# A change to a kernel

A Trainium2 kernel in Tile. Each change is traced through the code before it is run; then its result is given, and at the end why.

## The inputs

The reference program's inputs, by name, type and shape:

~~~text
x: float32 [128, 128, 2048]
itok_B_0_15: int32 [128]
itok_B_8_3872: int32 [128]
L0_cond_weights: float32 [16, 128, 128]
L1_cond_log_dt: float32 [128]
L1_cond_C: float32 [128, 64, 2]
L1_cond_log_A_real: float32 [128, 64]
L1_cond_A_imag: float32 [128, 64]
L1_cond_D: float32 [128]
~~~

## The kernel

This version passes the check below. Lines that stand in the diff are not repeated here, as marked.

~~~python
# ... lines 1 to 5 stand in the diff
from concourse.masks import make_identity
F32 = mybir.dt.float32
FR = mybir.dt.float32r
I32 = mybir.dt.int32
U8 = mybir.dt.uint8
AF = mybir.ActivationFunctionType
ALU = mybir.AluOpType
PSUM = bass.MemoryType.PSUM
DRAM = bass.MemoryType.DRAM
P = 128
NB = 128
T = 2048
SEGS = (4, 4)
# ... lines 19 to 27 stand in the diff
LOG2E = 1.4426950408889634
LN2_HI = 0.693359375
LN2_LO = -2.12194440e-4
def _inv2pi():
    v = 1.0 / (2.0 * math.pi)
    c1 = math.floor(v * 2**14) / 2**14
    c2 = math.floor((v - c1) * 2**26) / 2**26
    return c1, c2, v - c1 - c2
C1, C2, C3 = _inv2pi()
def _body(ctx, tc, x, cond, lens, w0, log_dt, cmat, log_ar, a_im, dvec, out):
    nc = tc.nc
    H = P
    const = ctx.enter_context(tc.tile_pool(name="const", bufs=1))
    dram = ctx.enter_context(tc.tile_pool(name="dram", bufs=1, space=DRAM))
    ps_y = ctx.enter_context(tc.tile_pool(name="ps_y", bufs=1, space=PSUM))
    ps_u = ctx.enter_context(tc.tile_pool(name="ps_u", bufs=2, space=PSUM))
    ps_a = ctx.enter_context(tc.tile_pool(name="ps_a", bufs=4, space=PSUM))
# ... lines 45 to 65 stand in the diff
        return pin(nc.sync.dma_start(*args))
    def mm(*args, **kw):
# ... lines 68 to 73 stand in the diff
            self.nch = 2 * SEGS[s]
            self.bs = P // self.nch
            self.ng = NB // self.bs
            self.banks = self.nch // 4
            self.xb = 8 // self.nch
            self.n = NB * self.banks
            self.at = 0
            self.fetched = 0
            self.xi, self.wb = {}, {}
            self.stage = None
        def fetch(self):
            s, b0 = self.s, self.fetched * self.xb
            if b0 >= NB:
                return
            assert self.fetched <= (self.at // self.banks) // self.xb + 2
            self.fetched += 1
            ts = self.nch * P
            xi = xin_pool.tile([P, self.xb, ts], F32, tag="xi", name=f"xi{s}_{b0}")
            dma(xi, x[b0 : b0 + self.xb, :, SEG0[s] : SEG0[s] + ts].rearrange("b c t -> c b t"))
# ... lines 93 to 102 stand in the diff
            g, bi = divmod(b, self.bs)
            if bi == 0 and half == 0:
                self.stage = self.pools[g % len(self.pools)].tile([P, H, self.nch, self.bs], F32, tag="stage", name=f"stage{self.s}_{g}")
            while self.fetched <= b // self.xb + ahead and self.fetched * self.xb < NB:
                self.fetch()
            ps = ps_a.tile([P, 4, P], F32, tag="aux", name=f"l0_{self.s}_{b}_{half}")
# ... lines 109 to 115 stand in the diff
    stores = []
    def store():
        if stores:
            s, g, stage, k = stores.pop(0)
            q = H // NPIECE
            hs = slice(k * q, (k + 1) * q)
            dma(
                xt_d[s][hs, :, g, :].rearrange("h t n -> t h n"),
                stage[:, hs].rearrange("p h c b -> p h (c b)"),
# ... lines 125 to 146 stand in the diff
        lnf = small("lnf", NB)
        v.tensor_copy(lnf, lni)
        ti = small("ti", T // P, I32)
        nc.gpsimd.iota(ti, [[P, T // P]], base=0, channel_multiplier=1)
        tf = small("tf", T // P)
        v.tensor_copy(tf, ti)
        for s in range(NSEG):
# ... lines 154 to 163 stand in the diff
        cc = small("cc", 2 * NST)
        nc.sync.dma_start(cc, cmat.rearrange("h n r -> h (n r)"))
        la = small("la")
        nc.sync.dma_start(la, log_ar)
        ai = small("ai")
        nc.sync.dma_start(ai, a_im)
        def exp_parts(xv, w, tag):
            n, r, u = (pool.tile([P, 16 * NST], F32, tag="b4", bufs=6, name=f"e{k}_{tag}")[:, :w] for k in range(3))
            v.tensor_scalar(r, xv, -87.0, 88.0, ALU.max, ALU.min)
            v.tensor_scalar(n, r, LOG2E, MAGIC, ALU.mult, ALU.add)
            v.tensor_scalar(n, n, -MAGIC, None, ALU.add)
            v.scalar_tensor_tensor(r, n, -LN2_HI, r, ALU.mult, ALU.add)
            v.scalar_tensor_tensor(r, n, -LN2_LO, r, ALU.mult, ALU.add)
            v.tensor_scalar(u, r, 1.0 / 5040, None, ALU.mult)
            for k in (720, 120, 24, 6, 2):
                v.scalar_tensor_tensor(u, u, 1.0 / k, r, ALU.add, ALU.mult)
            v.scalar_tensor_tensor(r, u, 1.0, r, ALU.add, ALU.mult)
            sc = pool.tile([P, 16 * NST], I32, tag="b4", bufs=6, name=f"i_{tag}")
            v.tensor_scalar(sc[:, :w], n, 127.0, 8388608.0, ALU.add, ALU.mult)
            return r, sc[:, :w].bitcast(F32)
        def rnd(dst, src, grid=1.0):
            v.tensor_scalar(dst, src, MAGIC * grid, None, ALU.add)
            v.tensor_scalar(dst, dst, -MAGIC * grid, None, ALU.add)
        dt = small("dt", 1)
        p_, s_ = exp_parts(ldt, 1, "dt")
        v.scalar_tensor_tensor(dt, p_, 1.0, s_, ALU.add, ALU.mult)
        ea = small("ea")
        p_, s_ = exp_parts(la, NST, "la")
        v.scalar_tensor_tensor(ea, p_, 1.0, s_, ALU.add, ALU.mult)
        re = small("re")
        v.tensor_scalar(re, ea, dt[:, 0:1], -1.0, ALU.mult, ALU.mult)
        th = small("th")
        v.tensor_scalar(th, ai, dt[:, 0:1], None, ALU.mult)
        yield
        th1r = small("th1", NST, FR)
        v.tensor_copy(th1r, th)
        th1 = th1r.bitcast(F32)
        th2 = small("th2")
        v.tensor_sub(th2, th, th1)
        a0 = small("a0")
        a1 = small("a1")
        a2 = small("a2")
        fhi = small("fhi")
        flo = small("flo")
        v.tensor_scalar(a0, th1, C1, None, ALU.mult)
        rnd(a1, a0)
        v.tensor_sub(a0, a0, a1)
        v.tensor_scalar(a1, th2, C1, None, ALU.mult)
        v.scalar_tensor_tensor(a1, th1, C2, a1, ALU.mult, ALU.add)
        v.tensor_scalar(a2, th2, C2, None, ALU.mult)
        v.scalar_tensor_tensor(a2, th, C3, a2, ALU.mult, ALU.add)
        v.tensor_add(fhi, a0, a1)
        rnd(fhi, fhi, 2.0**-12)
        v.tensor_sub(a0, a0, fhi)
        v.tensor_add(a0, a0, a1)
        v.tensor_add(flo, a0, a2)
        yield
        NP9 = 9 * NST
        ang = pool.tile([P, 2, NP9], F32, tag="ang", name="ang")
        g = ang[:, 0, :]
        q = ang[:, 1, :]
        for k in range(9):
            v.tensor_scalar(g[:, k * NST : (k + 1) * NST], fhi, float(2**k), None, ALU.mult)
        rnd(q, g)
        v.tensor_sub(g, g, q)
        for k in range(9):
            gk = g[:, k * NST : (k + 1) * NST]
            v.scalar_tensor_tensor(gk, flo, float(2**k), gk, ALU.mult, ALU.add)
        rnd(q, g)
        v.tensor_sub(g, g, q)
        v.tensor_scalar(q, g, 0.25, None, ALU.add)
        tmp = pool.tile([P, 16 * NST], F32, tag="b4", bufs=6, name="tmp9")[:, :NP9]
        rnd(tmp, q)
        v.tensor_sub(q, q, tmp)
        v.tensor_scalar(ang, ang, 2.0 * math.pi, None, ALU.mult)
        v.tensor_scalar(ang, ang, -3.1415925, 3.1415925, ALU.max, ALU.min)
        yield
        sh = small("sh")
        nc.scalar.activation(sh, g[:, :NST], AF.Sin, scale=0.5)
        nc.scalar.activation(ang, ang, AF.Sin)
        sn, cs = g, q
        rem = pool.tile([P, 16 * NST], F32, tag="b4", bufs=6, name="rem")[:, :NP9]
        for k in range(9):
            v.tensor_scalar(rem[:, k * NST : (k + 1) * NST], re, float(2**k), None, ALU.mult)
        p_, s_ = exp_parts(rem, NP9, "mag")
        er = small("er")
        v.tensor_scalar(a0, s_[:, :NST], -1.0, None, ALU.add)
        v.tensor_mul(a1, p_[:, :NST], s_[:, :NST])
        v.tensor_add(a0, a0, a1)
        v.tensor_mul(a0, a0, cs[:, :NST])
        v.tensor_mul(a1, sh, sh)
        v.scalar_tensor_tensor(er, a1, -2.0, a0, ALU.mult, ALU.add)
        v.scalar_tensor_tensor(rem, p_, 1.0, s_, ALU.add, ALU.mult)
        v.tensor_mul(sn, sn, rem)
        v.tensor_mul(cs, cs, rem)
        yield
        def pw(k):
            return cs[:, k * NST : (k + 1) * NST], sn[:, k * NST : (k + 1) * NST]
# ... lines 262 to 275 stand in the diff
        v.tensor_mul(csr, ni, ai)
        v.tensor_mul(a0, nr, ea)
        v.tensor_sub(csr, csr, a0)
        v.tensor_mul(csi, ni, ea)
        v.tensor_mul(a0, nr, ai)
        v.tensor_add(csi, csi, a0)
        v.tensor_scalar(csi, csi, -1.0, None, ALU.mult)
        v.reciprocal(a1, den)
        v.tensor_mul(csr, csr, a1)
        v.tensor_mul(csi, csi, a1)
        yield
        def cmul(o_r, o_i, x_r, x_i, y_r, y_i, t):
            v.tensor_mul(o_r, x_r, y_r)
            v.tensor_mul(t, x_i, y_i)
            v.tensor_sub(o_r, o_r, t)
            v.tensor_mul(o_i, x_r, y_i)
            v.tensor_mul(t, x_i, y_r)
            v.tensor_add(o_i, o_i, t)
# ... lines 294 to 306 stand in the diff
            v.tensor_copy(o_r[:, 1, :], b_r)
            v.tensor_copy(o_i[:, 1, :], b_i)
            for lev in range(1, 4):
                n = 2**lev
                b_r, b_i = (a[:, None, :].to_broadcast([P, n, NST]) for a in pw(k0 + lev))
                cmul(o_r[:, n : 2 * n, :], o_i[:, n : 2 * n, :], o_r[:, :n, :], o_i[:, :n, :],
                     b_r, b_i, ctmp[:, :n, :])
        powers(gr, gi, 0)
        yield
        powers(hr, hi, 4)
        yield
# ... lines 318 to 324 stand in the diff
                for k in range(4):
                    nc.tensor.transpose(pt[:, k, :], asm[:, k].rearrange("p n r -> p (n r)"), ident)
                nc.scalar.copy(tab[:, :, qd * 4 : qd * 4 + 4].rearrange("p h k -> p k h"), pt)
                yield tab
            if idx is not None:
                nc.sync.dma_start(
                    tab_d[:, :, idx, :].rearrange("g p n -> p g n"),
                    tab.rearrange("p (g h) k -> p g (h k)", h=HG),
                )
        def run_table(holder, *args):
            for tab in emit_table(*args):
                holder[0] = tab
                yield
        hold = [None]
        yield from run_table(hold, 4, ((hr, 2.0), (hi, -2.0)), "a1c")
        a1c = hold[0]
        cmul16((zr, zi), (gr, gi), (csr, csi))
        yield
        yield from run_table(hold, None, ((zr, 1.0), (zi, 1.0)), "cg")
        cg = hold[0]
        zt = pool.tile([P, 127], F32, tag="zt", name="zt")
        v.memset(zt, 0.0)
        nc.sync.dma_start(kp_d[:, 0:127], zt)
        d1 = pool.tile([1, H], F32, tag="d1", name="d1")
        nc.sync.dma_start(d1, dvec.rearrange("(o h) -> o h", o=1))
        v.tensor_scalar(d1, d1, 1.0, None, ALU.add)
        for q4 in range(4):
            kp = ps_u.tile([16, 32, 16], F32, tag="u", name=f"kp{q4}")
            hq = slice(q4 * 32, q4 * 32 + 32)
# ... lines 354 to 360 stand in the diff
            yield
        cmul16((zr, zi), (hr, hi), (cpr, cpi))
        yield
        yield from run_table(hold, 0, ((gr, 1.0), (gr, 1.0)), "gr")
        yield from run_table(hold, 1, ((gi, 1.0), (gi, 1.0)), "gi")
# ... lines 366 to 376 stand in the diff
        nc.scalar.copy(lr, pt[:, 0, :])
        nc.scalar.copy(li, pt[:, 1, :])
        yield
    stage_pool = ctx.enter_context(tc.tile_pool(name="stage", bufs=1))
    with ExitStack() as st:
        stage_pool0 = st.enter_context(tc.tile_pool(name="stage0", bufs=1))
        prep_pool = st.enter_context(tc.tile_pool(name="prep", bufs=1))
        tab_pool = st.enter_context(tc.tile_pool(name="tabp", bufs=2))
        gen = prep(prep_pool, tab_pool)
        next(gen)
        first = First(0, (stage_pool0, stage_pool))
        done = False
        for k in range(first.n):
            first.unit()
            store()
            if k % PACE == 0 and not done and next(gen, 0) == 0:
                done = True
        for _ in gen:
            pass
        for _ in range(2):
            store()
    with ExitStack() as st:
        xs_pool = st.enter_context(tc.tile_pool(name="xs", bufs=3))
        s_pool = st.enter_context(tc.tile_pool(name="st", bufs=2))
        xr_pool = st.enter_context(tc.tile_pool(name="xr", bufs=3))
        o_pool = st.enter_context(tc.tile_pool(name="o", bufs=2))
        w_pool = st.enter_context(tc.tile_pool(name="wts", bufs=2))
        g_pool = st.enter_context(tc.tile_pool(name="gen", bufs=1))
        units = [(s, h) for s in range(NSEG) for h in range(H)]
        U = {}
        def w_load(s, h0):
            if s == 0 and h0 % HG == 0:
# ... lines 409 to 445 stand in the diff
            pb = ps_a.tile([P, 2, 2, P], F32, tag="aux", name=f"pb{s}_{h0}")
            for k in range(2):
                for half in range(2):
                    tr(pb[:, k, half, :], bt[:, k, half * 8 : half * 8 + 8, :].rearrange("p i j -> p (i j)"), ident)
# ... lines 450 to 469 stand in the diff
            nch = 2 * SEGS[s]
            xr = xr_pool.tile([P, nch, P], F32, tag="xr", name=f"xr{s}_{h}")
            dma(xr, xt_d[s][h])
            U[(*u, "xr")] = xr
        def carry_load(u):
            s, h = u
            sr = s_pool.tile([P, SEGS[s], NB], F32, tag="sr", bufs=3, name=f"sr{s}_{h}")
            if s > 0:
                dma(sr[:, 0, :], car_d[s - 1][h])
            U[(*u, "sr")] = sr
        def split(u):
            s, h = u
            m = SEGS[s]
            bs = P // (2 * m)
# ... lines 484 to 490 stand in the diff
            xh = xs_pool.tile([P, 2, m * NB], FR, tag="xh", name=f"xh{s}_{h}")
# ... lines 492 to 499 stand in the diff
            xp, xh, xl = U[(*u, "x")]
            pu = ps_u.tile([P, SEGS[u[0]], NB], F32, tag="u", name=f"u{u[0]}_{u[1]}")
            puf = pu.rearrange("p c b -> p (c b)")
            ops = [(w["bh"], xh), (w["bh"], xl), (w["bl"], xh)]
            k = 0
            for r in range(2):
                for a, b in ops:
                    mm(puf, a[:, r, :], b[:, r, :], start=k == 0, stop=k == 5, skip_group_check=True)
                    k += 1
            U[(*u, "u")] = pu
        def chain(u, k):
            s, h = u
# ... lines 512 to 528 stand in the diff
            if co is not None:
                dma(car_d[s][h], co)
        def ssplit(u):
            s, h = u
            m = SEGS[s]
            sr = U[(*u, "sr")]
# ... lines 535 to 542 stand in the diff
            xp, xh, xl = U[(*u, "x")]
            if part == 0:
                U[(*u, "y")] = tuple(
                    ps_y.tile([P, SEGS[u[0]], NB], F32, tag=f"y{r}", name=f"y{r}_{u[0]}_{u[1]}") for r in range(2)
                )
            dst, c, r, start = ((0, 0, 0, True), (1, 1, 0, True), (1, 0, 1, False))[part]
            d = U[(*u, "y")][dst].rearrange("p c b -> p (c b)")
            for k, (a, b) in enumerate(((w["th"], xh), (w["th"], xl), (w["tl"], xh))):
                mm(d, a[:, c * P : (c + 1) * P], b[:, r, :], start=start and k == 0, stop=False, skip_group_check=True)
        def cmm(u, par):
            w = U[(*u, "w")]
            sh, sl, k0 = U[(*u, "s")]
            d = U[(*u, "y")][par][:, k0:].rearrange("p c b -> p (c b)")
            for k, (a, b) in enumerate(((w["ch"], sh), (w["ch"], sl), (w["cl"], sh))):
                mm(d, a[:, par * P : (par + 1) * P], b[:, k0:].rearrange("p c b -> p (c b)"),
# ... lines 558 to 564 stand in the diff
            if part >= nch // 2:
                return
            xp = U[(*u, "x")][0]
            if part == 0:
                U[(*u, "o")] = o_pool.tile([P, nch, P], F32, tag="o", name=f"o{s}_{h}")
            if part % 2 == 0:
                U[(*u, "z")] = ps_a.tile([P, 4, P], F32, tag="aux", name=f"z{s}_{h}_{part}")
            o, z = U[(*u, "o")], U[(*u, "z")]
            for k in range(2):
# ... lines 574 to 580 stand in the diff
            dma(out[:, h, SEG0[s] : SEG0[s] + 2 * P * SEGS[s]], o.rearrange("p c t -> p (c t)"))
            for key in ("w", "x", "u", "sr", "s", "y", "o", "z"):
                U.pop((*u, key), None)
        n = len(units)
        def at(i, f, *args):
            if 0 <= i < n:
                f(units[i], *args)
        def pair(i, f):
            if 0 <= i < n and units[i][1] % 2 == 0:
                f(*units[i])
# ... lines 591 to 608 stand in the diff
            s, h = u
            if h == 0 and s + 1 < NSEG:
                first = First(s + 1, (stage_pool,))
                period = (H - 8) // first.ng
            todo = 0
            if first is not None:
                g, ph = divmod(h, period)
                if g < first.ng:
                    nf = FILL[s]
                    np_ = period - nf
                    if ph < np_:
                        want = NPIECE - (NPIECE * (ph + 1)) // np_
                        while len(stores) > want:
                            store()
                        if ph == np_ - 1:
                            while first.fetched * first.xb < min(NB, first.at // first.banks + 3 * first.xb):
                                first.fetch()
                    else:
                        ph -= np_
                        todo = (32 * (ph + 1)) // nf - (32 * ph) // nf
                else:
                    store()
                    store()
            else:
                store()
                store()
            def l0(left):
                nonlocal todo
                want = (todo_all * left) // 7
                while todo > want:
                    first.unit()
# ... lines 640 to 656 stand in the diff
            l0(4)
            at(i, tmm, 2)
            at(i - 1, outz, 2)
            l0(3)
            at(i, cmm, 0)
            at(i, merge, 0)
            at(i + 1, chain, 2)
            at(i - 1, outz, 3)
            l0(2)
            at(i, cmm, 1)
# ... lines 667 to 681 stand in the diff
def kernel(**inputs):
    import numpy as np
    import concourse.bacc as bacc
    from concourse.bass_utils import run_bass_kernel_spmd
    nc = bacc.Bacc("TRN2", target_bir_lowering=False, num_devices=1)
    arrays, args = {}, []
    for name in _INS:
        a = np.ascontiguousarray(inputs[name])
        arrays[f"in_{name}"] = a
        args.append(nc.dram_tensor(f"in_{name}", a.shape, mybir.dt.from_np(a.dtype), kind="ExternalInput").ap())
    args.append(nc.dram_tensor("out_0", (NB, P, T), F32, kind="ExternalOutput").ap())
    with ExitStack() as es:
        tc = es.enter_context(tile.TileContext(nc))
        with ExitStack() as ctx:
            _body(ctx, tc, *args)
    r = run_bass_kernel_spmd(nc, [arrays], core_ids=[0])
    return r.results[0]["out_0"]
~~~

## The check

Each version is built for the chip and then run in the instruction-level simulator with its race detector on. The run must end, and the outputs must be finite and agree with the reference within bounds. A version can fail by a data race, a semaphore race, a deadlock, NaN or inf, wrong values, a read of memory that it has not written, or a refusal by the build. The simulator fills memory that was never written with NaN and refuses most reads of bytes that still belong to an earlier tile. Tile gives a tile its slot at its first write; tiles of one tag take their slots in the order in which the code first writes them, while other ready work may be reordered; a deadlock over slots is found when the kernel is built.

## Change 1, to the kernel above

~~~diff
--- before.py
+++ after.py
@@ -1,5 +1,5 @@
 import math
-from contextlib import ExitStack
+from contextlib import ExitStack, nullcontext
 import concourse.bass as bass
 import concourse.tile as tile
 from concourse import mybir
@@ -19,9 +19,13 @@
 NSEG = len(SEGS)
 HG = 8
 NPIECE = 16
+NREP = 32
 FILL = (4, 4)
 PRIO = 200
 PACE = 4
+GEN1 = 5
+PINS = "av"
+SWAP = [k ^ 1 for k in range(32)]
 NST = 64
 SEG0 = [2 * P * sum(SEGS[:k]) for k in range(NSEG)]
 MAGIC = 12582912.0
@@ -45,21 +49,21 @@
     xin_pool = ctx.enter_context(tc.tile_pool(name="xin", bufs=3))
     wb_pool = ctx.enter_context(tc.tile_pool(name="wb", bufs=4))
     xt_d = [dram.tile([H, P, n, P], F32, name=f"xt{s}") for s, n in enumerate(2 * m for m in SEGS)]
-    wp_d = dram.tile([16 * P, P], F32, name="wp_d")
     kp_d = dram.tile([H, 383], F32, name="kp_d")
-    rep_d = [dram.tile([P, HG, 383], F32, name=f"rep{g}") for g in range(H // HG)]
+    rep_d = [dram.tile([NREP, HG, 383], F32, name=f"rep{g}") for g in range(H // HG)]
     tab_d = dram.tile([H // HG, P, 6, HG * 16], F32, name="tab_d")
     car_d = [dram.tile([H, P, NB], F32, name=f"car{s}") for s in range(NSEG - 1)]
     ident = const.tile([P, P], F32, name="ident")
     make_identity(nc, ident)
-    rotm = const.tile([P, P], F32, name="rotm")
     lr = const.tile([P, H], F32, name="lr")
     li = const.tile([P, H], F32, name="li")
     mask = [const.tile([P, 2, m, NB], U8, name=f"mask{s}") for s, m in enumerate(SEGS)]
-    gidx = const.tile([P, NB], I32, name="gidx")
+    gidx = const.tile([1, NB], I32, name="gidx")
+    wsb = const.tile([P, 16, P], F32, name="wsb")
     def bcast(src, n):
         return bass.AP(tensor=src.tensor, offset=src.offset, ap=[[0, P], [1, n]])
     pinned = [False]
+    picks = []
     def pin(ins):
         return tc.keep_in_program_order(ins) if pinned[0] else ins
     def dma(*args):
@@ -68,6 +72,14 @@
         return pin(nc.tensor.matmul(*args, **kw))
     def tr(*args):
         return pin(nc.tensor.transpose(*args))
+    def acopy(*args):
+        return pina(nc.scalar.copy(*args))
+    def vec(op, *args):
+        return pinv(getattr(nc.vector, op)(*args))
+    def pina(ins):
+        return tc.keep_in_program_order(ins) if pinned[0] and "a" in PINS else ins
+    def pinv(ins):
+        return tc.keep_in_program_order(ins) if pinned[0] and "v" in PINS else ins
     class First:
         def __init__(self, s, pools):
             self.s, self.pools = s, pools
@@ -93,10 +105,11 @@
             for k in range(self.xb):
                 b = b0 + k
                 wb = wb_pool.tile([P, P], F32, tag="wb", name=f"wb{s}_{b}")
-                nc.gpsimd.indirect_dma_start(
-                    out=wb[:, :], out_offset=None, in_=wp_d[:, :],
-                    in_offset=bass.IndirectOffsetOnAxis(ap=gidx[:, b : b + 1], axis=0),
-                )
+                with tc.issue_after(picks[-4].ins) if len(picks) >= 4 else nullcontext():
+                    at = nc.gpsimd.value_load(gidx[0:1, b : b + 1], min_val=0, max_val=15 * P)
+                    picks.append(
+                        pin(nc.gpsimd.tensor_copy(wb, wsb.rearrange("p k d -> p (k d)")[:, bass.ds(at, P)]))
+                    )
                 self.xi[b], self.wb[b] = xi[:, k], wb
         def unit(self, ahead=2):
             b, half = divmod(self.at, self.banks)
@@ -109,7 +122,7 @@
             for k in range(4):
                 c = half * 4 + k
                 mm(ps[:, k, :], self.xi[b][:, c * P : (c + 1) * P], self.wb[b], start=True, stop=True)
-            nc.scalar.copy(self.stage[:, :, half * 4 : half * 4 + 4, bi].rearrange("p d c -> p c d"), ps)
+            acopy(self.stage[:, :, half * 4 : half * 4 + 4, bi].rearrange("p d c -> p c d"), ps)
             self.at += 1
             if bi == self.bs - 1 and half == self.banks - 1:
                 stores.extend((self.s, g, self.stage, k) for k in range(NPIECE))
@@ -125,22 +138,12 @@
             )
     def prep(pool, tabp):
         v = nc.vector
-        def small(name, w=NST, dt=F32):
-            return pool.tile([P, w], dt, tag=name, name=name)
-        ci = small("ci", NB, I32)
-        nc.sync.dma_start(ci, bcast(cond, NB))
-        cf = small("cf", NB)
-        v.tensor_copy(cf, ci)
-        pi = small("pi", 1, I32)
-        nc.gpsimd.iota(pi, [[0, 1]], base=0, channel_multiplier=1)
-        pf = small("pf", 1)
-        v.tensor_copy(pf, pi)
-        v.tensor_scalar(cf, cf, 128.0, pf[:, 0:1], ALU.mult, ALU.add)
-        v.tensor_copy(gidx, cf)
-        wt = tabp.tile([P, 16, P], F32, tag="tab", name="wt")
-        nc.sync.dma_start(wt, w0.rearrange("k c d -> c k d"))
-        v.tensor_tensor(wt, wt, ident[:, None, :].to_broadcast([P, 16, P]), ALU.add)
-        nc.sync.dma_start(wp_d.rearrange("(k c) d -> c k d", c=P), wt)
+        def small(name, w=NST, dt=F32, tag=None):
+            return pool.tile([P, w], dt, tag=tag or name, name=name)
+        nc.sync.dma_start(wsb, w0.rearrange("k c d -> c k d"))
+        v.tensor_tensor(wsb, wsb, ident[:, None, :].to_broadcast([P, 16, P]), ALU.add)
+        nc.sync.dma_start(gidx, cond.rearrange("(o b) -> o b", o=1))
+        v.tensor_scalar(gidx, gidx, P, None, ALU.mult)
         yield
         lni = small("ci2", NB, I32)
         nc.sync.dma_start(lni, bcast(lens, NB))
@@ -154,10 +157,6 @@
             for c in range(2 * SEGS[s]):
                 k = SEG0[s] // P + c
                 v.tensor_scalar(mask[s][:, c % 2, c // 2, :], lnf, tf[:, k : k + 1], None, ALU.is_gt)
-        idp = ident.rearrange("p (n r) -> p n r", r=2)
-        rop = rotm.rearrange("p (n r) -> p n r", r=2)
-        v.tensor_copy(rop[:, :, 1], idp[:, :, 0])
-        v.tensor_scalar(rop[:, :, 0], idp[:, :, 1], -1.0, None, ALU.mult)
         yield
         ldt = small("ldt", 1)
         nc.sync.dma_start(ldt, log_dt.rearrange("(h o) -> h o", o=1))
@@ -262,14 +261,17 @@
         ccv = cc.rearrange("p (n r) -> p n r", r=2)
         c0, c1 = ccv[:, :, 0], ccv[:, :, 1]
         ei = pw(0)[1]
-        nr, ni, csr, csi, cpr, cpi = (small(n) for n in ("nr", "ni", "csr", "csi", "cpr", "cpi"))
+        nr, ni, csr, csi, cpr = (
+            small(n, tag=t) for n, t in (("nr", "th"), ("ni", "th2"), ("csr", "flo"), ("csi", "la"), ("cpr", "re"))
+        )
+        cpi = small("cpi")
         v.tensor_mul(nr, c0, er)
         v.tensor_mul(a0, c1, ei)
         v.tensor_sub(nr, nr, a0)
         v.tensor_mul(ni, c0, ei)
         v.tensor_mul(a0, c1, er)
         v.tensor_add(ni, ni, a0)
-        den = small("den")
+        den = small("den", tag="fhi")
         v.tensor_mul(den, ea, ea)
         v.tensor_mul(a0, ai, ai)
         v.tensor_add(den, den, a0)
@@ -294,13 +296,16 @@
         l1r, l1i = pw(0)
         cmul(cpr, cpi, csr, csi, l1r, l1i, a0)
         gr, gi, hr, hi, zr, zi = (pool.tile([P, 16, NST], F32, tag="b4", bufs=6, name=f"pw{k}") for k in range(6))
-        ctmp = pool.tile([P, 8, NST], F32, tag="ctmp", name="ctmp")
+        def scratch():
+            return pool.tile([P, 8, NST], F32, tag="t2", name="ctmp")
         def cmul16(o, x, y):
             y = [a[:, None, :].to_broadcast([P, 8, NST]) for a in y]
+            ctmp = scratch()
             for k in range(2):
                 c = slice(8 * k, 8 * k + 8)
                 cmul(o[0][:, c], o[1][:, c], x[0][:, c], x[1][:, c], *y, ctmp)
         def powers(o_r, o_i, k0):
+            ctmp = scratch()
             v.memset(o_r[:, 0, :], 1.0)
             v.memset(o_i[:, 0, :], 0.0)
             b_r, b_i = pw(k0)
@@ -318,7 +323,7 @@
         def emit_table(idx, rows, name):
             tab = tabp.tile([P, H, 16], F32, tag="tab", name=f"tab_{name}")
             for qd in range(4):
-                asm = pool.tile([P, 4, NST, 2], F32, tag="asm", name=f"asm_{name}_{qd}")
+                asm = pool.tile([P, 4, NST, 2], F32, tag="t2", name=f"asm_{name}_{qd}")
                 for r, (src, f) in enumerate(rows):
                     v.tensor_scalar(asm[:, :, :, r], src[:, qd * 4 : qd * 4 + 4, :], f, None, ALU.mult)
                 pt = ps_y.tile([P, 4, H], F32, tag=f"y{qd % 2}", name=f"pt_{name}_{qd}")
@@ -354,7 +359,7 @@
             for k in range(32):
                 h = q4 * 32 + k
                 nc.tensor.matmul(kp[:, k, :], a1c[:, h, :], cg[:, h, :], start=True, stop=True)
-            ksb = pool.tile([16, 32, 16], F32, tag="ksb", name=f"ksb{q4}")
+            ksb = pool.tile([16, 32, 16], F32, tag="t2", name=f"ksb{q4}")
             nc.scalar.copy(ksb, kp)
             v.tensor_add(ksb[0:1, :, 0], ksb[0:1, :, 0], d1[:, hq])
             nc.sync.dma_start(kp_d[hq, 127:383].rearrange("h (i j) -> i h j", j=16), ksb)
@@ -366,11 +371,11 @@
         yield from run_table(hold, 2, ((zr, 1.0), (zi, 1.0)), "a1b")
         yield from run_table(hold, 3, ((zi, -1.0), (zr, 1.0)), "a2b")
         yield from run_table(hold, 5, ((hi, -2.0), (hr, -2.0)), "a2c")
-        asm = pool.tile([P, 4, NST, 2], F32, tag="asm", name="asm_l")
+        asm = pool.tile([P, 4, NST, 2], F32, tag="t2", name="asm_l")
         b_r, b_i = pw(8)
         for r in range(2):
             v.tensor_copy(asm[:, 0, :, r], b_r)
-            v.tensor_copy(asm[:, 1, :, r], b_i)
+            v.tensor_scalar(asm[:, 1, :, r], b_i, 2.0 * r - 1.0, None, ALU.mult)
         pt = ps_y.tile([P, 4, H], F32, tag="y0", name="pt_l")
         for k in range(2):
             nc.tensor.transpose(pt[:, k, :], asm[:, k].rearrange("p n r -> p (n r)"), ident)
@@ -409,37 +414,47 @@
                 dma(
                     rep_d[h0 // HG],
                     bass.AP(tensor=kp_d[0:1, 0:1].tensor, offset=kp_d[h0 : h0 + 1, 0:1].offset,
-                            ap=[[0, P], [383, HG], [1, 383]]),
+                            ap=[[0, NREP], [383, HG], [1, 383]]),
                 )
             if h0 % HG == 0:
                 tabs = w_pool.tile([P, 6, HG, 16], F32, tag="tabs", name=f"tabs{s}_{h0}")
                 dma(tabs.rearrange("p a h k -> p a (h k)"), tab_d[h0 // HG])
                 U["tabs"] = tabs
             traw = g_pool.tile([P, 2, 256], F32, tag="traw", bufs=2, name=f"traw{s}_{h0}")
-            r0 = rep_d[h0 // HG][0:1, h0 % HG : h0 % HG + 1, 127:128]
-            dma(
-                traw,
-                bass.AP(tensor=r0.tensor, offset=r0.offset, ap=[[HG * 383 - 1, P], [383, 2], [1, 256]]),
-            )
+            for q in range(0, P, NREP):
+                r0 = rep_d[h0 // HG][0:1, h0 % HG : h0 % HG + 1, 127 - q : 128 - q]
+                dma(
+                    traw[q : q + NREP],
+                    bass.AP(tensor=r0.tensor, offset=r0.offset, ap=[[HG * 383 - 1, NREP], [383, 2], [1, 256]]),
+                )
             U[(s, h0, "l")] = (U["tabs"], traw)
         def w_gen(s, h0):
             tabs, traw = U[(s, h0, "l")]
             k0 = h0 % HG
             tmp = g_pool.tile([P, 2, 16, 16], F32, tag="gtmp", name=f"gtmp{s}_{h0}")
-            def outer(a1, a2, rev, name):
+            d3 = [P, 16, 16]
+            made = []
+            for a1, a2, rev, name in ((2, 3, True, "bt"), (4, 5, False, "cr")):
                 o = g_pool.tile([P, 2, 16, 16], F32, tag=name, name=f"{name}{s}_{h0}")
-                d3 = [P, 16, 16]
+                made.append(o)
+                if name == "cr":
+                    U[(s, h0, "g")] = (traw, *made)
                 for k in range(2):
                     x1, x2, g1, g2 = (tabs[:, i, k0 + k, :] for i in (a1, a2, 0, 1))
                     if rev:
                         x1, x2, g1, g2 = (a[:, ::-1] for a in (x1, x2, g1, g2))
                     i1, i2 = (a[:, :, None].to_broadcast(d3) for a in (x1, x2))
                     j1, j2 = (a[:, None, :].to_broadcast(d3) for a in (g1, g2))
-                    nc.gpsimd.tensor_tensor(o[:, k], i1, j1, ALU.mult)
-                    nc.gpsimd.tensor_tensor(tmp[:, k], i2, j2, ALU.mult)
-                nc.gpsimd.tensor_tensor(o, o, tmp, ALU.add)
-                return o
-            U[(s, h0, "g")] = (traw, outer(2, 3, True, "bt"), outer(4, 5, False, "cr"))
+                    yield pin(nc.gpsimd.tensor_tensor(o[:, k], i1, j1, ALU.mult))
+                    yield pin(nc.gpsimd.tensor_tensor(tmp[:, k], i2, j2, ALU.mult))
+                yield pin(nc.gpsimd.tensor_tensor(o, o, tmp, ALU.add))
+        gens = []
+        def gen_some(k):
+            while gens and k > 0:
+                if next(gens[0], None) is None:
+                    gens.pop(0)
+                else:
+                    k -= 1
         def w_split(s, h0):
             traw, bt, cr = U.pop((s, h0, "g"))
             U.pop((s, h0, "l"))
@@ -450,20 +465,15 @@
             def parts(src, shape, name):
                 hi = w_pool.tile(shape, FR, tag=name + "h", name=f"{name}h{s}_{h0}")
                 lo = w_pool.tile(shape, FR, tag=name + "l", name=f"{name}l{s}_{h0}")
-                nc.scalar.copy(hi, src)
-                nc.vector.tensor_sub(lo, src, hi.bitcast(F32))
+                acopy(hi, src)
+                vec("tensor_sub", lo, src, hi.bitcast(F32))
                 return hi, lo
             bh, bl = parts(pb, [P, 2, 2, P], "b")
             th, tl = parts(traw, [P, 2, 256], "t")
             ch, cl = parts(cr.rearrange("p h i j -> p h (i j)"), [P, 2, 256], "c")
-            rr = w_pool.tile([P, 2, P], F32, tag="rr", name=f"rr{s}_{h0}")
-            for k in range(2):
-                h = h0 + k
-                nc.vector.tensor_scalar(rr[:, k], ident, lr[:, h : h + 1], None, ALU.mult)
-                nc.vector.scalar_tensor_tensor(rr[:, k], rotm, li[:, h : h + 1], rr[:, k], ALU.mult, ALU.add)
             for k in range(2):
                 U[(s, h0 + k, "w")] = dict(
-                    th=th[:, k], tl=tl[:, k], bh=bh[:, k], bl=bl[:, k], ch=ch[:, k], cl=cl[:, k], r=rr[:, k]
+                    th=th[:, k], tl=tl[:, k], bh=bh[:, k], bl=bl[:, k], ch=ch[:, k], cl=cl[:, k]
                 )
         def load(u):
             s, h = u
@@ -484,7 +494,7 @@
             xr = U.pop((*u, "xr")).rearrange("p g (c r b) -> p g c r b", r=2, b=bs)
             xp = xs_pool.tile([P, 2, m, NB], F32, tag="xp", bufs=4, name=f"xp{s}_{h}")
             for r in range(2):
-                nc.vector.tensor_copy(
+                acopy(
                     xp[:, r].rearrange("p c (g b) -> p c g b", b=bs),
                     xr[:, :, :, r, :].rearrange("p g c b -> p c g b"),
                 )
@@ -492,8 +502,8 @@
             xl = xs_pool.tile([P, 2, m * NB], FR, tag="xl", name=f"xl{s}_{h}")
             for r in range(2):
                 f = xp[:, r].rearrange("p c b -> p (c b)")
-                nc.scalar.copy(xh[:, r], f)
-                nc.vector.tensor_sub(xl[:, r], f, xh[:, r].bitcast(F32))
+                acopy(xh[:, r], f)
+                vec("tensor_sub", xl[:, r], f, xh[:, r].bitcast(F32))
             U[(*u, "x")] = (xp, xh, xl)
         def bmm(u):
             w = U[(*u, "w")]
@@ -512,17 +522,18 @@
             last = k == SEGS[s] - 1
             if k >= SEGS[s] or (last and s == NSEG - 1):
                 return
-            pu, sr, w = U[(*u, "u")], U[(*u, "sr")], U[(*u, "w")]
-            if s > 0 or k > 0:
-                mm(pu[:, k, :], w["r"], sr[:, k, :], start=False, stop=True, skip_group_check=True)
+            pu, sr = U[(*u, "u")], U[(*u, "sr")]
+            dst = sr[:, k + 1, :] if not last else s_pool.tile([P, NB], F32, tag="co", bufs=3, name=f"co{s}_{h}")
+            with tc.high_priority(offset=PRIO):
+                if s == 0 and k == 0:
+                    acopy(dst, pu[:, k, :])
+                else:
+                    sw = s_pool.tile([P, NB], F32, tag="sw", name=f"sw{s}_{h}_{k}")
+                    vec("stream_shuffle", sw, sr[:, k, :], SWAP)
+                    vec("scalar_tensor_tensor", dst, sr[:, k, :], lr[:, h : h + 1], pu[:, k, :], ALU.mult, ALU.add)
+                    vec("scalar_tensor_tensor", dst, sw, li[:, h : h + 1], dst, ALU.mult, ALU.add)
             if last:
-                co = s_pool.tile([P, NB], F32, tag="co", name=f"co{s}_{h}")
-                with tc.high_priority(offset=PRIO):
-                    nc.scalar.copy(co, pu[:, k, :])
-                U[(*u, "co")] = co
-            else:
-                with tc.high_priority(offset=PRIO):
-                    nc.scalar.copy(sr[:, k + 1, :], pu[:, k, :])
+                U[(*u, "co")] = dst
         def carry_store(u):
             s, h = u
             co = U.pop((*u, "co"), None)
@@ -535,8 +546,8 @@
             k0 = 1 if s == 0 else 0
             sh = s_pool.tile([P, m, NB], FR, tag="sh", name=f"sh{s}_{h}")
             sl = s_pool.tile([P, m, NB], FR, tag="sl", name=f"sl{s}_{h}")
-            nc.scalar.copy(sh[:, k0:], sr[:, k0:])
-            nc.vector.tensor_sub(sl[:, k0:], sr[:, k0:], sh[:, k0:].bitcast(F32))
+            acopy(sh[:, k0:], sr[:, k0:])
+            pin(nc.gpsimd.tensor_sub(sl[:, k0:], sr[:, k0:], sh[:, k0:].bitcast(F32)))
             U[(*u, "s")] = (sh, sl, k0)
         def tmm(u, part):
             w = U[(*u, "w")]
@@ -558,7 +569,7 @@
                    start=False, stop=k == 2, skip_group_check=True)
         def merge(u, par):
             xp = U[(*u, "x")][0]
-            nc.vector.copy_predicated(xp[:, par], mask[u[0]][:, par], U[(*u, "y")][par])
+            vec("copy_predicated", xp[:, par], mask[u[0]][:, par], U[(*u, "y")][par])
         def outz(u, part):
             s, h = u
             nch = 2 * SEGS[s]
@@ -574,7 +585,7 @@
                 c = 2 * part + k
                 tr(z[:, c % 4, :], xp[:, c % 2, c // 2, :], ident)
             if part % 2 == 1:
-                nc.scalar.copy(o[:, part * 2 - 2 : part * 2 + 2, :], z)
+                acopy(o[:, part * 2 - 2 : part * 2 + 2, :], z)
         def out_store(u):
             s, h = u
             o = U[(*u, "o")]
@@ -591,18 +602,19 @@
         pinned[0] = True
         for i in (0, 2, 4):
             pair(i, w_load)
-        pair(0, w_gen)
+        gens.append(w_gen(0, 0))
+        gen_some(99)
         for i in range(4):
             at(i, load)
         for i in range(2):
             at(i, carry_load)
             at(i, split)
         pair(0, w_split)
-        pair(2, w_gen)
+        gens.append(w_gen(0, 2))
+        gen_some(99)
         at(0, bmm)
         for k in range(4):
             at(0, chain, k)
-        at(0, carry_store)
         at(0, ssplit)
         first = None
         for i, u in enumerate(units):
@@ -640,17 +652,20 @@
                     todo -= 1
             todo_all = todo
             at(i + 4, load)
+            at(i - 1, carry_store)
+            at(i - 2, out_store)
             at(i + 2, carry_load)
             at(i + 2, split)
             at(i + 1, bmm)
             at(i + 1, chain, 0)
             l0(6)
             at(i, tmm, 0)
+            pair(i + 4, lambda *u: gens.append(w_gen(*u)))
+            gen_some(GEN1)
             at(i - 1, outz, 0)
             l0(5)
             pair(i + 2, w_split)
             pair(i + 6, w_load)
-            pair(i + 4, w_gen)
             at(i, tmm, 1)
             at(i + 1, chain, 1)
             at(i - 1, outz, 1)
@@ -667,15 +682,15 @@
             at(i, merge, 1)
             at(i + 1, chain, 3)
             at(i + 1, ssplit)
+            gen_some(5 - GEN1)
             l0(1)
-            at(i + 1, carry_store)
-            at(i - 1, out_store)
             l0(0)
             if h == H - 1 and first is not None:
                 assert first.at == first.n
                 first = None
         for part in range(4):
             at(n - 1, outz, part)
+        at(n - 2, out_store)
         at(n - 1, out_store)
 _INS = ["x", "itok_B_0_15", "itok_B_8_3872", "L0_cond_weights", "L1_cond_log_dt", "L1_cond_C",
         "L1_cond_log_A_real", "L1_cond_A_imag", "L1_cond_D"]
~~~

### Trace

1. Hunks, in order.
- Imports and constants: `nullcontext`, `NREP = 32`, `GEN1 = 5`, `PINS = "av"`, `SWAP`.
- `wp_d` and `rotm` are gone. `rep_d` has 32 rows, `gidx` is [1,128], and `wsb` is [128,16,128] in SBUF.
- `acopy`, `vec`, `pina` and `pinv` pin ScalarE and VectorE work once `pinned[0]` is set.
- `fetch`: the indirect DMA becomes `value_load` plus a GpSimd `tensor_copy` from `wsb`.
- `prep`: weights and indices go into SBUF. Tags are shared: "th", "th2", "flo", "la", "re", "fhi", and "t2" for scratch, asm and ksb. `li` gets an alternating sign.
- `w_load`: `traw` arrives in four DMAs. `w_gen` becomes a generator with pinned GpSimd ops. `w_split` loses `rr`.
- `split`, `chain`, `ssplit`, `merge`, `outz`: copies move to ScalarE or are pinned. The carry uses `stream_shuffle`, and `co` has 3 slots.
- Order: the prologue uses `gens`, `carry_store` and `out_store` come later, and bt generation runs before `w_split`.

2. Does the dynamic pick stay in bounds? `gidx` holds 128*cond and the maximum is 15*128 = 1920. 1920+128 = 2048, the width of the flattened `wsb`. The DMA, then the add of `ident`, write `wsb` before `First` is built, since `next(gen)` runs to the first yield. Both GpSimd operands are in SBUF. In bounds and written.

3. Does the replica addressing hold? For q=96, row p of the block reads offset 127-96 + p*(3064-1) = 31 + p*3064 - p. At p=31 the column starts at 0, in row 31, the last of 32. At q=0, p=0 it covers 127..382, inside 383. The start 127-(q+p) equals the old one, so the data match.

4. Is the rotation right? The old code added `rotm` scaled by `li` through PE. `rotm` has column 2n+1 = e(2n) and column 2n = -e(2n+1). Output row 2n is lr*s[2n] - li*s[2n+1], and row 2n+1 is lr*s[2n+1] + li*s[2n]. The new sign is 2r-1: -1 at r=0 and +1 at r=1, and `SWAP` exchanges neighbours inside 32 partitions. Each `scalar_tensor_tensor` has at most one PSUM tensor (`pu`). The values agree.

5. Do shared tags in `prep` overwrite live values? `nr` takes "th" and `ni` takes "th2", both last used for the angles. `csr` takes "flo", last used in the `gk` loop. `csi` takes "la", last read by `exp_parts`. `cpr` takes "re", last read for `rem`. `den` takes "fhi". `ea`, `ai` and `er` keep their own tags. Within "t2", `powers` and `cmul16` finish with `ctmp` before the next tile is written. No inversion is visible in the printed part.

6. Are the later stores safe? `co(i+1)` is made in trip i and stored in trip i+2, so two are live against 3 slots. `out_store(i-2)` precedes `outz(i-1, 0)`, with 2 slots of "o". Unit 128 loads its carry at i=126, while that of unit 0 is stored at i=1. At the tail, n-2 and n-1 are stored after the last `outz`, still two tiles.

7. Generator timing: each `w_gen` yields 10 ops. Even trip i appends i+4 and runs 5 (bt), and the odd trip runs 5 (cr). `w_split(i+2)` therefore finds its entry complete. bt(i+4), one slot, is written before the transposes of `w_split(i+2)` in code order. GpSimd waits there for PE. What does PE need first? `bmm(i+1)`, `tmm(i, 0)`, `outz(i-1, 0)` and first-layer matmuls, whose `wb` was picked two b's earlier. None lies behind bt(i+4) on GpSimd, so with order kept per engine this place does not close a cycle.

8. The prologue, after `pinned[0] = True`. Pinned sync-queue order comes from `for i in (0, 2, 4): pair(i, w_load)`, then `for i in range(4): at(i, load)`. So the sync queue has traw0, traw2, traw4, then xr0, xr1, xr2, xr3. `traw` has `bufs=2`. Can traw4 be written? It takes the slot of traw0, which needs every reader of traw0 finished.

9. The readers of traw0 are in `w_split(0,0)`: `th, tl = parts(traw, ...)`, that is `acopy(hi, src)` and `vec("tensor_sub", ...)`. In the old code these were plain `nc.scalar.copy` and `nc.vector.tensor_sub`, unpinned, so they could run ahead of the splits. Now `PINS = "av"` pins both.

10. What is pinned before that `acopy` on ScalarE? `at(i, split)` for i=0,1 precedes `pair(0, w_split)`. `split(0)` begins with `acopy(xp[:, r]..., xr[...])`, reading xr0. xr0 is written by `dma(xr, xt_d[s][h])`, pinned on sync behind traw4.

11. Could anything break this? The first write of traw4 is the q=0 DMA of `w_load(0,4)`, and units[4] = (0,4) has even h, so it is issued. A third slot does not exist. `high_priority` touches only `chain`. `xr` has its own pool. The cycle is: traw4 DMA waits for the release of traw0; the release waits for the th copy on ScalarE; the th copy waits behind the xp copies of `split(0)`; these wait for the xr0 DMA; xr0 waits behind traw4. VectorE shows it too: the tl subtraction stands behind the xl subtraction of `split(0)`.

12. Does a smaller pin matter here? The similar case xr3 (slot of xr0, 3 bufs) is harmless, since xr0 itself is issued ahead of it. Only the traw path closes.

13. Ranking: values, bounds and lifetimes hold in the printed lines. The slot cycle in the prologue is on every schedule that respects the pins, and it would be met at build, before any data move. What remains uncertain is how strictly `keep_in_program_order` binds; the Trainium skill does not say. Forecast: deadlock over the slots of "traw".

Verdict before the run: it deadlocks (chance of passing: 14 in 100).

### Result

The version deadlocked.

~~~text
DeadlockException: Deadlock detected!
Tile traw0_4_4188 (needed by I-4189, InstDMACopy from kernel.py::70) is waiting for a slot of tag 'traw' of pool 'gen' (bufs=2); all of that tag's slots are held by traw0_0_4178, traw0_2_4183.
Tile wb1_4_5409 (needed by I-5419, InstTensorCopy from kernel.py::111) is waiting for a slot of tag 'wb' of pool 'wb' (bufs=4); all of that tag's slots are held by wb1_0_5176, wb1_1_5189, wb1_2_5202, wb1_3_5368.
Tile cr0_2_4258 (needed by I-4259, InstTensorTensor from kernel.py::448) is waiting for a slot of tag 'cr' of pool 'gen' (bufs=1); all of that tag's slots are held by cr0_0_4200.
If the tiles on a line above must be live at the same time, raise bufs= for their tag or give some of them another tag.
  line 708, in kernel: with ExitStack() as es:
~~~

## Trying a fix

Step 11 found it: traw0_4 is the tile whose first DMA (I-4188's successor number, I-4189) waits, and traw0_0 and traw0_2 are the two holders. The cr0_2 wait on cr0_0 follows from it, since ch is copied in the same w_split; the wb1_4 line likely does too.

~~~diff
--- before.py
+++ after.py
@@ -601,5 +601,5 @@
                 f(*units[i])
         pinned[0] = True
-        for i in (0, 2, 4):
+        for i in (0, 2):
             pair(i, w_load)
         gens.append(w_gen(0, 0))
@@ -611,4 +611,5 @@
             at(i, split)
         pair(0, w_split)
+        pair(4, w_load)
         gens.append(w_gen(0, 2))
         gen_some(99)
~~~

The sync queue becomes traw0, traw2, xr0 to xr3, traw4. Now split(0) and split(1) get their inputs, w_split(0, 0) can release traw0, and traw4 follows, as w_load(i + 6) follows w_split(i + 2) in each even trip. No tile or byte is added. xr3 waits only for split(0). The risk left is a fault that this deadlock hid, in later trips; a pass is likelier than not. Chance of passing: 71 in 100.

The patched version passed the check.

The pass confirms that moving the third `w_load` removes the deadlock; the patch was not run on a chip. It cures the fault and keeps the pins. The load loses only a place in the queue at which it had to wait for the reads of `w_split(0, 0)` in any case. By the code, running the `load` loop before the three `w_load` calls would also break the cycle; that order was not run. One label in the try is wrong: the number in `traw0_4_4188` belongs to the tile, so there is no I-4188 in the message; the waiting instruction, I-4189, is named rightly.

## Why change 1 failed

A DMA that waits for a slot holds back what is pinned behind it on its queue, so no reader whose end frees that slot may depend on a later entry. The rule comes from the pins in the code and from the slot lines of the message. Before the change the loads had the same order, but the copies and subtractions of `w_split` were unpinned and could run before `split(0)`.

On a chip. The build stops while the instructions are being ordered, so no program exists and nothing reaches a chip.

The trace in hindsight. Steps 8 to 11 decided it, and the message and the passing run bear them out. The result settles step 13's doubt about how strictly `keep_in_program_order` binds, at least far enough to close this cycle. Step 7 argued that the early bt generation closes no cycle; the patched version keeps that order and passed. For the shared tags of step 5, the pass found no wrong values.

To carry over. When the reads that release a pool slot become pinned to program order, check whether a DMA needing that slot is queued ahead of a load on which those reads, or earlier pinned work of the same engine, depend. Check the prologue separately, since its order differs from the steady loop.
